# A change to a kernel

A Trainium2 kernel in raw Bass for eight cores. Each change is traced through the code before it is run; then its result is given, and at the end why.

## The inputs

From the reference program:

~~~python
kernel_name = 'mk_prb_d1_jaxref_1024_7a6278'
def setup_inputs(seed: int = 0):
    np.random.seed(seed)
    _w = jnp.asarray
    def _L0_attn_setup():
        import jax, jax.numpy as jnp
        import numpy as np
        LN_EPS = 1e-05
        key = jax.random.key(seed)
        ks = jax.random.split(key, 6)
        B, L, H, N = (4, 4096, 1024, 64)
        x = jax.random.normal(ks[0], (B, L, H), dtype=jnp.float32)
        gamma = jnp.ones((H,), dtype=jnp.float32)
        beta = jnp.zeros((H,), dtype=jnp.float32)
        LR = jax.random.normal(ks[1], (N,), dtype=jnp.float32)
        LI = jax.random.normal(ks[2], (N,), dtype=jnp.float32)
        CR = jax.random.normal(ks[3], (H, N), dtype=jnp.float32)
        CI = jax.random.normal(ks[4], (H, N), dtype=jnp.float32)
        D = jax.random.normal(ks[5], (H,), dtype=jnp.float32)
        return {'x': x, 'gamma': gamma, 'beta': beta, 'LR': LR, 'LI': LI, 'CR': CR, 'CI': CI, 'D': D}
    _L0_attn_in = _L0_attn_setup()
    def _L0_ffn_setup():
        import jax, jax.numpy as jnp
        import numpy as np
        B, S, H = (4, 2048, 1024)
        F = 4096
        E = 8
        JITTER_EPS = 0.01
        def _sparse_mixer_top2(scores, jitter_eps):
            vals, idx = jax.lax.top_k(scores, 2)
            neg_inf = -jnp.inf
            m1 = vals[:, :1]
            factor1 = jnp.maximum(jnp.abs(scores), m1)
            mask1 = (m1 - scores) / factor1 > 2 * jitter_eps
            p1 = jax.nn.softmax(jnp.where(mask1, neg_inf, scores), axis=-1)
            mult1 = jnp.take_along_axis(p1, idx[:, :1], axis=-1)[:, 0]
            m2 = vals[:, 1:2]
            factor2 = jnp.maximum(jnp.abs(scores), m2)
            mask2 = (m2 - scores) / factor2 > 2 * jitter_eps
            top1_onehot = jnp.arange(scores.shape[-1])[None, :] == idx[:, :1]
            s2 = jnp.where(top1_onehot, neg_inf, scores)
            p2 = jax.nn.softmax(jnp.where(mask2, neg_inf, s2), axis=-1)
            mult2 = jnp.take_along_axis(p2, idx[:, 1:2], axis=-1)[:, 0]
            return (mult1, mult2, idx)
        key = jax.random.key(seed)
        k0, k1, k2, k3, k4 = jax.random.split(key, 5)
        hidden_states = jax.random.normal(k0, (B, S, H), dtype=jnp.float32)
        gate_w = jax.random.normal(k1, (E, H), dtype=jnp.float32) * 0.02
        w1 = jax.random.normal(k2, (E, F, H), dtype=jnp.float32) * 0.02
        w2 = jax.random.normal(k3, (E, H, F), dtype=jnp.float32) * 0.02
        w3 = jax.random.normal(k4, (E, F, H), dtype=jnp.float32) * 0.02
        return {'hidden_states': hidden_states, 'gate_w': gate_w, 'w1': w1, 'w2': w2, 'w3': w3}
    _L0_ffn_in = _L0_ffn_setup()
    _d = {
        "L0_attn_x": _L0_attn_in["x"],
        "L0_attn_gamma": _L0_attn_in["gamma"],
        "L0_attn_beta": _L0_attn_in["beta"],
        "L0_attn_LR": _L0_attn_in["LR"],
        "L0_attn_LI": _L0_attn_in["LI"],
        "L0_attn_CR": _L0_attn_in["CR"],
        "L0_attn_CI": _L0_attn_in["CI"],
        "L0_attn_D": _L0_attn_in["D"],
        "L0_ffn_gate_w": _L0_ffn_in["gate_w"],
        "L0_ffn_w1": _L0_ffn_in["w1"],
        "L0_ffn_w2": _L0_ffn_in["w2"],
        "L0_ffn_w3": _L0_ffn_in["w3"],
    }
    _x0 = _d["L0_attn_x"]
    _d["L0_attn_x"] = jax.random.normal(jax.random.fold_in(jax.random.key(seed), 1), (1, 16384, 1024), dtype=_x0.dtype)
    del _x0
    return _d
~~~

## The kernel

This version passes the check below. Parts that the changes do not touch are left out, as marked.

~~~python
import math
import numpy as np
import concourse.bass as bass
import concourse.mybir as mybir
from concourse.bass_utils import run_bass_kernel_spmd
F32 = mybir.dt.float32
BF16 = mybir.dt.bfloat16
I32 = mybir.dt.int32
AF = mybir.ActivationFunctionType
OP = mybir.AluOpType
H = 1024
L = 16384
NCORE = 8
LC = L // NCORE
T = 128
NOWN = LC // T
NPRE = (L - LC) // T
# ... lines 18 to 29 stand in the diff
NF = F // 128
NBLK = 24
NSLOT = 40
EPS = 1e-5
JIT2 = 0.02
TWO_PI = float(np.float32(2.0 * math.pi))
TWO_PI_ERR = float(np.float64(TWO_PI) - 2.0 * math.pi)
# ... lines 37 to 43 stand in the diff
    for s in range(E * NSLOT):
        places += [s] * (1 if s % NSLOT < NF else DOWN_STEPS)
    steps, pe, act, ev = {}, {}, {}, {}
    at = 0
    pair_pe = []
    def put(name, n, least):
        nonlocal at
        while places[at] < least:
            at += 1
        steps.setdefault(places[at], []).append((name, n))
        at += 1
        return places[at - 1]
    total = 4 * NPAIR + 2 * NGRP
    done = 0
    groups = 0
    def group(g):
        for h in range(2):
            last_group = put("group", (g, h), pair_pe[8 * g + 7] + 1)
        return last_group
    for p in range(NPAIR):
        for k in range(4):
# ... lines 65 to 71 stand in the diff
            groups += 1
            done += 2
        pe.setdefault(here, []).append(("pair", p))
        pair_pe.append(here)
    group(groups)
    for h in range(2):
        put("affine", h, 0)
    for h in range(2):
        last = put("u", (0, h), 0)
    slot = last + 1
    y_slot = []
    for i in range(2 * NOWN + 1):
# ... lines 84 to 91 left out
        for name in ("prod_a", "prod_b", "prod_s"):
            last = put(name, i, slot + 1)
        if j + 1 < NOWN:
            put("state", i, 0)
            last = put("u", (j + 1, h), 0)
        slot = last if last % NSLOT >= NF else last + 1
    pool = {}
    for j in range(NOWN):
# ... lines 100 to 106 stand in the diff
            where, ready = (q, i), q * NSLOT + 2 * (i - 9) + 2
            if i >= NBLK:
                where, ready = (q + 1, i - NBLK), e
        pool.setdefault(where, []).append(j)
        assert j + 2 >= NOWN or ready + 2 <= y_slot[2 * (j + 2)], (j, ready, y_slot[2 * (j + 2)])
    assert slot < E * NSLOT
    return steps, pe, act, pool
def build_program():
    nc = bass.Bass("TRN2", target_bir_lowering=False)
    d_x = nc.dram_tensor("x_shift", [L, H], F32, kind="ExternalInput").ap()
    d_mask = nc.dram_tensor("mask_pre", [128, NPRE], F32, kind="ExternalInput").ap()
    d_gw = nc.dram_tensor("gate_wT", [H, E], F32, kind="ExternalInput").ap()
    d_w13 = nc.dram_tensor("w13", [E, 16, 128, 4096], F32, kind="ExternalInput").ap()
    d_w2 = nc.dram_tensor("w2", [E, 8, 128, 4096], F32, kind="ExternalInput").ap()
    d_cr = nc.dram_tensor("CR", [H, NST], F32, kind="ExternalInput").ap()
    d_ci = nc.dram_tensor("CI", [H, NST], F32, kind="ExternalInput").ap()
    d_gamma = nc.dram_tensor("gamma", [H], F32, kind="ExternalInput").ap()
    d_beta = nc.dram_tensor("beta", [H], F32, kind="ExternalInput").ap()
    d_D = nc.dram_tensor("Dvec", [H], F32, kind="ExternalInput").ap()
    d_lr = nc.dram_tensor("LR", [NST], F32, kind="ExternalInput").ap()
# ... lines 127 to 133 stand in the diff
    HTF = A("HTF", [128, 16 * CAP], F32)
# ... lines 135 to 141 stand in the diff
    SLOTI = A("SLOTI", [128, 2 * NOWN], I32)
    PASSI = A("PASSI", [128, 64], I32)
    XROW = A("XROW", [128, NX * 48], I32)
    LISTB = A("LISTB", [128, (E + NX) * NTT * 2], F32)
    ATAB = A("ATAB", [128, GRP * 128], BF16)
    FT = A("FT", [128, 8 * 128], BF16)
    TT = A("TT", [128, 3 * H], BF16)
    CC = A("CC", [128, 2 * H], BF16)
    GBB = A("GBB", [128, 2 * H], F32)
    SSB = A("SSB", [128, 3 * 512], F32)
    OWNS = A("OWNS", [128, 64], F32)
    PST = A("PST", [128, 64], F32)
    LAM = A("LAM", [128, 64], F32)
    MASKB = A("MASKB", [128, NPRE], BF16)
    KI32 = A("KI32", [128, 1], I32)
    WRK = A("WRK", [128, 4608], F32)
    RING = [RINGF[:, i * 2048:(i + 1) * 2048].bitcast(BF16) for i in range(8)]
    HT = HTF[:, :].bitcast(BF16)
# ... lines 160 to 166 stand in the diff
    C1, C2 = CC[:, 0:H], CC[:, H:2 * H]
    GB, BB = GBB[:, 0:H], GBB[:, H:2 * H]
    SB = [SSB[:, i * 512:(i + 1) * 512] for i in range(3)]
    R1, NB1, R2 = (OWNS[:, i * 16:(i + 1) * 16] for i in range(3))
    WB = WRK[:, :].bitcast(BF16)
    XP = [GB, BB, WRK[:, 0:H], WRK[:, H:2 * H]]
    NB = [WB[:, 4096 + i * H:4096 + (i + 1) * H] for i in range(4)]
    NR = [WB[:, i * H:(i + 1) * H] for i in range(2)]
    UB = [WB[:, 2048 + i * H:2048 + (i + 1) * H] for i in range(2)]
    PR = [WB[:, 4096 + i * 512:4096 + (i + 1) * 512] for i in range(4)]
    PQ = [WB[:, 6144 + i * 512:6144 + (i + 1) * 512] for i in range(2)]
    YT = [ATAB[:, :].bitcast(F32), WRK[:, 3584:4608]]
    RP = GBB[:, :]
    KF = GBB[:, 0:H]
    PTMP = WRK[:, 0:H]
# ... lines 182 to 188 stand in the diff
    GATEF = WRK[:, 4544:4608]
    ONEHOT, BEFORE, ONES = (ROUTEB[:, i * 128:(i + 1) * 128] for i in range(3))
    RSC = [RINGF[:, 7 * 2048 + i * 128:7 * 2048 + (i + 1) * 128] for i in range(16)]
    GATEC = RSC[10][:, 0:64]
# ... lines 193 to 199 left out
    PS = [nc.alloc_psum_tensor(f"PSF{i}", [128, 512], F32) for i in range(8)]
    PBT = PS[7][:, :].bitcast(BF16)
# ... lines 202 to 244 left out
        v.reduce_sum(per_tile(3), r3(RSC[4]), axis=mybir.AxisListType.X)
        v.reduce_max(per_tile(1), r3(RSC[8]), axis=mybir.AxisListType.X)
# ... lines 247 to 260 left out
        v.reduce_sum(per_tile(6), r3(RSC[4]), axis=mybir.AxisListType.X)
# ... lines 262 to 293 left out
            v.tensor_copy(SLOTI[:, k * NOWN:(k + 1) * NOWN], RSM[:, (8 + k) * 16:(9 + k) * 16])
        return v.drain()
    def o3(a):
        return a.rearrange("p (g o) -> p g o", o=1)
# ... lines 298 to 304 stand in the diff
        return v.drain()
    def pass_extra(v):
        n = RSM[:, 160:168]
        x = RSM[:, 168:176]
        tmp = RSM[:, 176:184]
        v.tensor_scalar(x, n, float(CAP), None, OP.is_gt)
        for i in range(NX):
            v.memset(RSC[9][:, i:i + 1], float(i))
# ... lines 313 to 321 left out
        cum, alt = RSC[0][:, 0:E], RSC[0][:, E:2 * E]
        v.tensor_copy(cum, x)
        v.drain()
        for step in (1, 2, 4):
# ... lines 326 to 328 left out
            cum, alt = alt, cum
        past, here = RSC[1][:, 0:NX * E], RSC[2][:, 0:NX * E]
# ... lines 331 to 338 left out
        en, xn_, nn = RSC[3][:, 0:NX], RSC[3][:, 8:8 + NX], RSC[3][:, 16:16 + NX]
        v.reduce_sum(o3(en), p3, axis=mybir.AxisListType.X)
# ... lines 341 to 345 left out
        v.reduce_sum(o3(nn), h3, axis=mybir.AxisListType.X)
        v.tensor_scalar(en, en, float(E - 1), None, OP.min)
        v.drain()
        start, off = RSC[3][:, 24:24 + NX], RSC[3][:, 32:32 + NX]
        v.tensor_tensor(start, order, xn_, OP.subtract)
        v.drain()
        v.tensor_scalar(start, start, float(CAP), float(CAP), OP.mult, OP.add)
        v.drain()
        v.tensor_sub(nn, nn, start)
# ... lines 355 to 369 stand in the diff
        v.tensor_tensor(rows, o3(en).broadcast_to([128, NX, 48]), per_pass(RSC[9][:, 16:64]), OP.mult)
        v.drain()
        v.tensor_tensor(rows, rows, per_pass(RSC[5][:, 0:48]), OP.add)
        v.drain()
        v.tensor_copy(XROW[:, :].rearrange("p (g c) -> p g c", c=48), rows)
        return v.drain()
    def inv_sqrt(v, y, val, bits, half, tmp, rounds):
        v.tensor_scalar(bits, val.bitcast(I32), 1, None, OP.arith_shift_right)
# ... lines 378 to 404 left out
    def double(v, tab, lo, hi, m, k):
        src, dst = tab[:, lo:lo + m], tab[:, hi:hi + m]
# ... lines 407 to 445 left out
    def advance(v, h, k, add):
        src, dst = SB[cur[h]], SB[cur[2]]
# ... lines 448 to 453 left out
    SEM_NAMES = (
# ... lines 455 to 460 left out
        "pre_in_0", "pre_in_1", "pre_in_2", "pre_in_3", "pre_st", "pre_x", "pre_mm", "grp", "gb_in",
        "nr_0", "nr_1", "u_rdy", "fwd_mm", "prod", "st_ev", "inv_mm", "y_ev", "y_add_0", "y_add_1",
        "base_out", "list_in", "row_0", "row_1", "row_2", "row_3", "row_4", "xt_tr", "xt_ev",
        "ring_0", "ring_1", "ring_2", "ring_3", "ring_4", "ring_5", "ring_6", "ring_7",
        "gu_mm", "silu", "gmul", "dn_mm", "dn_ev", "tail_mm", "tail_ev", "added",
        "adds_settled", "adds_done") + tuple("tail_%d" % q for q in range(E + NX)) \
        + tuple("list_%d" % q for q in range(E, E + NX)) + tuple("own_x_%d" % j for j in range(NOWN)) \
        + tuple("xn_st_%d" % j for j in range(NTT))
# ... lines 469 to 480 stand in the diff
        own = E * NBLK // 8
        n = b // 8 + 1
        return 16 * (n if n <= own else 2 * n - own)
    def ring_sem(b):
        return sm["ring_%d" % (b % 8)]
    def entry(eng, reg, col):
        eng.reg_load(reg, PASSI[0:1, col:col + 1])
# ... lines 488 to 494 stand in the diff
        for h in range(2):
            sp.dma_start(out=LAM[64 * h:64 * h + 64, 8:9], in_=d_lr.rearrange("(p one) -> p one", one=1),
                         allow_slow_non_contiguous=True).then_inc(sm["lam_in"], 16)
            sp.dma_start(out=LAM[64 * h:64 * h + 64, 9:10], in_=d_li.rearrange("(p one) -> p one", one=1),
                         allow_slow_non_contiguous=True).then_inc(sm["lam_in"], 16)
        sp.dma_start(out=GATEF.rearrange("p (hc e) -> p hc e", e=E),
                     in_=d_gw.rearrange("(hc p) e -> p hc e", p=128),
                     allow_slow_non_contiguous=True).then_inc(sm["gate_in"], 16)
        for j in range(NOWN):
            sp.dma_start(out=XOWN[j], in_=d_x[(NPRE + j) * T:(NPRE + j + 1) * T, :]).then_inc(sm["own_x_%d" % j], 16)
        c3 = CSTG.rearrange("p (hc n) -> p hc n", n=2 * NST)
        sp.dma_start(out=c3[:, :, 0:NST], in_=d_cr.rearrange("(hc p) n -> p hc n", p=128)).then_inc(sm["c_in"], 16)
        sp.dma_start(out=c3[:, :, NST:2 * NST],
                     in_=d_ci.rearrange("(hc p) n -> p hc n", p=128)).then_inc(sm["c_in"], 16)
        sp.dma_start(out=DROW, in_=d_D.unsqueeze(0)).then_inc(sm["c_in"], 16)
        sp.wait_ge(sm["empty_ids"], 1)
        sp.wait_ge(sm["empty_w"], 1)
        sp.dma_start(out=d_list.rearrange("(c s) w -> c (s w)", s=CAP), in_=EMPTY).then_inc(sm["empty_stored"], 16)
        for j in range(NOWN):
            sp.wait_ge(sm["own_x_%d" % j], 16)
            sp.dma_start(out=d_out[j * T:(j + 1) * T, :], in_=XOWN[j]).then_inc(sm["base_out"], 16)
        for j in range(NOWN):
            sp.wait_ge(sm["own_n"], j + 1)
# ... lines 518 to 527 stand in the diff
        for q in range(E):
            load_list(q, q * LSTR)
        sp.wait_ge(sm["tables"], 1)
        for c in range(NPRE):
            if c >= 4:
                sp.wait_ge(sm["pre_x"], c - 3)
            sp.dma_start(out=XP[c % 4], in_=d_x[c * T:(c + 1) * T, :]).then_inc(sm["pre_in_%d" % (c % 4)], 16)
        sp.wait_ge(sm["pre_x"], NPRE)
        sp.dma_start(out=GB, in_=d_gamma.unsqueeze(0).partition_broadcast(128)).then_inc(sm["gb_in"], 16)
        sp.dma_start(out=BB, in_=d_beta.unsqueeze(0).partition_broadcast(128)).then_inc(sm["gb_in"], 16)
        for j in range(NOWN):
            if j >= 2:
                sp.wait_ge(sm["u_rdy"], 2 * (j - 1))
            sp.dma_start(out=NR[j % 2], in_=d_xn[j * T:(j + 1) * T, :]).then_inc(sm["nr_%d" % (j % 2)], 16)
        sp.wait_ge(sm["extra_tab"], 1)
# ... lines 543 to 546 left out
        sp.wait_ge(sm["adds_done"], 1)
        sp.wait_ge(sm["base_out"], 16 * NOWN)
        for b in range(2):
            sp.wait_ge(sm["y_add_%d" % b], 16 * NOWN // 2)
        sp.wait_ge(sm["added"], 64 * E)
        sp.wait_ge(sm["adds_settled"], E)
    def gpsimd_prog(g):
# ... lines 554 to 564 left out
        for k in range(2):
            g.iota(ids[:, :, k, 0:1], [[T, NOWN], [1, 1]], base=0, channel_multiplier=1).then_inc(sm["token_ids"], 1)
# ... lines 567 to 569 left out
        g.iota(EMPTY.bitcast(I32).rearrange("p (a w) -> p a w", w=2)[:, :, 0:1],
               [[1, CAP], [0, 1]], base=LC, channel_multiplier=0).then_inc(sm["empty_ids"], 1)
        wide = g.alloc_register("wide")
        nx = g.alloc_register("extra_passes")
        def load_block(q, i, e):
            b = q * NBLK + i
            was, wi = (b - 8) // NBLK, (b - 8) % NBLK
# ... lines 577 to 583 stand in the diff
                return
            table = (d_w13 if i < 16 else d_w2).rearrange("e i p (h c) -> (e i p h) c", h=2)
            for h in range(2):
                c = (q - E) * 2 * NBLK + 2 * i + h
                g.indirect_dma_start(
                    out=RING[b % 8][:, h * 2048:(h + 1) * 2048], out_offset=None, in_=table,
                    in_offset=bass.IndirectOffsetOnAxis(ap=XROW[:, c:c + 1], axis=0)).then_inc(ring_sem(b), 16)
        def gather_rows(q):
            g.wait_ge(list_sem(q), 16 * E if q < E else 16)
# ... lines 593 to 610 stand in the diff
                add_tile(q, 4, sm["tail_%d" % q])
        def settle_adds(q):
            g.wait_ge(sm["added"], 64 * (q + 1))
            with g.If_ne(entry(g, wide, 28 + q), 0):
                g.wait_ge(sm["tail_%d" % q], 16)
            g.sem_inc(sm["adds_settled"], 1)
        own_added = [0]
        def add_ready(q, i):
            for j in POOL_STEPS.get((q, i), ()):
                g.wait_ge(sm["y_ev"], 2 * (j + 1))
                g.dma_start(out=d_out[j * T:(j + 1) * T, :], in_=YT[j % 2],
                            accum_op=OP.add).then_inc(sm["y_add_%d" % (j % 2)], 16)
                own_added[0] += 1
# ... lines 624 to 632 left out
        for k in range(2):
            for j in range(NOWN):
                g.indirect_dma_start(
                    out=d_list[:, :], out_offset=bass.IndirectOffsetOnAxis(
                        ap=SLOTI[:, k * NOWN + j:k * NOWN + j + 1], axis=0),
                    in_=ENTRY[:, j * 4 + k * 2:j * 4 + k * 2 + 2], in_offset=None).then_inc(sm["scattered"], 16)
        for b in range(NTT):
            g.wait_ge(sm["xn_st_%d" % b], 16 * len(range(b, NOWN, NTT)))
        g.wait_ge(sm["pad_stored"], 16 * NTT)
# ... lines 642 to 644 left out
        for q in range(E):
            for i in range(NBLK):
                add_ready(q, i)
# ... lines 648 to 652 left out
                    settle_own()
                    add_rows(q - 1)
                if i == 7 and q + 1 < E:
                    gather_rows(q + 1)
                if i == 12 and q > 0:
                    settle_adds(q - 1)
        add_ready(E, 0)
        add_ready(E, 4)
        settle_own()
        add_rows(E - 1)
        settle_adds(E - 1)
        def extra(g, i):
            gather_rows(E + i)
            for b in range(NBLK):
# ... lines 667 to 671 left out
    def scalar_prog(s):
        s.wait_ge(sm["angles"], 1)
        s.activation(FAF, FP, AF.Sin, bias=NPI, scale=TWO_PI / 256.0)
        s.activation(FBF, LK, AF.Sin, bias=NPI, scale=TWO_PI / 256.0).then_inc(sm["waves"], 1)
# ... lines 676 to 683 left out
        s.activation(IA, FAF, AF.Identity, scale=WCOL)
# ... lines 685 to 687 left out
        s.activation(IAN, IA, AF.Identity, scale=-1.0)
# ... lines 689 to 691 left out
        def normal(j):
            s.wait_ge(sm["own_st"], j // 8 + 1)
            if j >= NTT:
                s.wait_ge(sm["xn_st_%d" % (j % NTT)], 16 * (j // NTT))
            s.activation(ROWS[j % NTT], XOWN[j], AF.Identity, bias=NB1[:, j:j + 1],
                         scale=R1[:, j:j + 1]).then_inc(sm["own_n"], 1)
        for j in range(NOWN):
            for h in range(2):
# ... lines 700 to 703 left out
                s.activation(XTF[n % 4], PS[n % 4][:, :], AF.Identity).then_inc(sm["xtv"], 1)
# ... lines 705 to 708 left out
        for k in range(4):
            s.wait_ge(sm["pow_tr"], k + 1)
            s.activation(ATAB[:, k * 512:(k + 1) * 512], PS[k][:, :], AF.Identity).then_inc(sm["pow_ev"], 1)
        s.activation(A1T, PS[3][:, 384:512], AF.Identity).then_inc(sm["pow_ev"], 1)
# ... lines 713 to 716 left out
        for h in range(2):
            hs = slice(h * 512, (h + 1) * 512)
            s.wait_ge(sm["resp_mm"], h + 1)
            s.activation(T1[:, hs], PS[h][:, :], AF.Identity)
            s.activation(T4[:, hs], PS[h][:, :], AF.Identity)
            s.activation(T2[:, hs], PS[2 + h][:, :], AF.Identity)
            s.drain()
            s.activation(T4[0:1, hs], PS[2 + h][0:1, :], AF.Identity)
# ... lines 725 to 742 stand in the diff
                    if j >= 2:
# ... lines 744 to 755 stand in the diff
                    s.wait_ge(sm["gu_mm"], u + 1)
# ... lines 757 to 781 stand in the diff
            experts(s, E + i)
        in_order(s, nx, extra)
    def tensor_prog(t):
# ... lines 785 to 791 left out
        def score(n):
            t.wait_ge(sm["xtv"], n + 1)
            j = n // 2
            for k in range(4):
                hc = 4 * (n % 2) + k
                mm = t.matmul(PS[7][:, j * 8:(j + 1) * 8], XTF[n % 4][:, k * 128:(k + 1) * 128],
                              GATEC[:, hc * E:(hc + 1) * E], start=(hc == 0), stop=(hc == 7), skip_group_check=True)
            mm.then_inc(sm["sc_mm"], 1)
        for n in range(2 * NOWN):
# ... lines 801 to 804 left out
            for k in range(4):
                hc = 4 * h + k
# ... lines 807 to 812 left out
        for hc in range(8):
# ... lines 814 to 826 left out
        t.matmul(PS[7][:, 256:384], ONES, ONEHOT, start=True, stop=True,
                 skip_group_check=True).then_inc(sm["rank_mm"], 1)
# ... lines 829 to 831 left out
        for i in range(GRP):
            mm = t.matmul(PS[6][:, 256:256 + NGRP], ATAB[:, i * 128:(i + 1) * 128], masks[:, i, :],
                          start=(i == 0), stop=(i == GRP - 1), skip_group_check=True)
        mm.then_inc(sm["gm_mm"], 1)
        t.wait_ge(sm["lags"], 1)
        t.wait_ge(sm["cs_ev"], 1)
        for h in range(2):
            mm = t.matmul(PS[4 + h][:, :], LK, C1F[:, h * 512:(h + 1) * 512], start=True, stop=True)
        mm.then_inc(sm["taps_mm"], 1)
# ... lines 841 to 847 left out
        wide = t.alloc_register("wide")
        rows = t.alloc_register("rows")
        flips = [0]
        halves = [0]
        def flip_rows(t, q, k):
            n = q * NTT + k
            t.wait_ge(sm["row_%d" % k], 16 * (q + 1))
            if n > 0:
                t.wait_ge(sm["xt_ev"], n)
# ... lines 857 to 859 left out
        def inverse(i, flipped):
# ... lines 861 to 863 left out
            t.wait_ge(sm["xt_ev"], flipped)
# ... lines 865 to 869 left out
            t.matmul(PS[7][:, :], IB, PR[3], start=False, stop=True,
                     skip_group_check=True).then_inc(sm["inv_mm"], 1)
        def forward(i):
# ... lines 873 to 878 left out
            mm = t.matmul(PS[5][:, :], FB, u, start=True, stop=True, skip_group_check=True)
            if j + 1 < NOWN:
                mm = t.matmul(PS[6][:, :], A1T, u, start=True, stop=True, skip_group_check=True)
            mm.then_inc(sm["fwd_mm"], 1)
        def prefix_pair(p):
            for c in (2 * p, 2 * p + 1):
                g, i = c // GRP, c % GRP
                t.wait_ge(sm["pre_x"], c + 1)
# ... lines 887 to 889 left out
                for h in range(2):
                    mm = t.matmul(PS[4 + h][:, :], a, NB[c % 4][:, h * 512:(h + 1) * 512], start=(i == 0),
                                  stop=(i == GRP - 1), skip_group_check=True)
            mm.then_inc(sm["pre_mm"], 1)
        def between(slot, flipped):
            for step, n in PE_STEPS.get(slot, ()):
                if step == "pair":
                    prefix_pair(n)
                if step == "half":
                    if n > 0:
                        inverse(n - 1, flipped)
                    if n < 2 * NOWN:
                        forward(n)
# ... lines 903 to 928 stand in the diff
                    if done > 0:
                        t.wait_ge(sm["y_ev"], done)
                    flip_rows(t, q + 1, (f - 16) // 2)
                if q + 1 < E and f >= 16:
# ... lines 933 to 982 stand in the diff
            flip_rows(t, 0, k)
        t.wait_ge(sm["resp_ev"], 2)
        t.wait_ge(sm["gm_ev"], 1)
        for q in range(E):
            experts(t, q)
        def extra(t, i):
            t.wait_ge(sm["y_ev"], 2 * NOWN)
            for k in range(NTT):
# ... lines 991 to 993 left out
    def vector_prog(v):
# ... lines 995 to 1001 left out
        v.sem_inc(sm["empty_w"], 1)
# ... lines 1003 to 1073 left out
        for j in range(NOWN):
            v.wait_ge(sm["own_x_%d" % j], 16)
            at = (j % 16) * 12
# ... lines 1077 to 1129 left out
        v.tensor_copy(PST[:, 48:48 + NGRP], PS[6][:, 256:256 + NGRP]).then_inc(sm["gm_ev"], 1)
# ... lines 1131 to 1136 left out
        v.tensor_add(KF[0:1], KF[0:1], DROW)
        v.drain().then_inc(sm["taps"], 1)
        pass_extra(v).then_inc(sm["extra_tab"], 1)
        v.wait_ge(sm["resp_ev"], 2)
# ... lines 1141 to 1148 stand in the diff
                    w = 1 if step == "stat1" else 0
                    c = 2 * n + w
                    v.wait_ge(sm["pre_in_%d" % (c % 4)], 16 * (c // 4 + 1))
                    v.bn_stats(PST[:, 12 * w:12 * w + 6], XP[c % 4][:, 0:512])
                    v.bn_stats(PST[:, 12 * w + 6:12 * w + 12], XP[c % 4][:, 512:1024])
                    v.drain()
                if step == "stat2":
                    for w in range(2):
                        v.bn_aggr(PST[:, 24 + 2 * w:26 + 2 * w], PST[:, 12 * w:12 * w + 12])
# ... lines 1158 to 1163 left out
                if step == "stat3":
# ... lines 1165 to 1168 left out
                    if n >= 2:
                        v.wait_ge(sm["pre_x"], 2 * n - 2)
# ... lines 1171 to 1173 left out
                    v.drain().then_inc(sm["pre_st"], 1)
                if step == "group":
                    g, h = n
                    if h == 0:
                        rs = PST[:, 56:58]
                        v.wait_ge(sm["pre_mm"], 8 * (g + 1))
# ... lines 1180 to 1185 left out
                        if g == 0:
                            v.wait_ge(sm["pad_stored"], 16 * NTT)
                    advance(v, h, 11, PS[4 + h][:, :]).then_inc(sm["grp"], 1)
                if step == "affine":
# ... lines 1190 to 1192 left out
                    src, dst = SB[cur[n]], SB[cur[2]]
# ... lines 1194 to 1224 left out
        def experts(v, q):
            for f in range(NF):
                for c in range(2):
                    u = unit(q, f, c)
# ... lines 1229 to 1236 stand in the diff
                    between(q * NSLOT + f)
            for k in range(8):
                if q < E:
                    between(q * NSLOT + NF + k)
        for k in range(NTT):
# ... lines 1242 to 1259 left out
def kernel(L0_attn_x, L0_attn_gamma, L0_attn_beta, L0_attn_LR, L0_attn_LI,
           L0_attn_CR, L0_attn_CI, L0_attn_D, L0_ffn_gate_w, L0_ffn_w1,
           L0_ffn_w2, L0_ffn_w3):
    x = np.ascontiguousarray(np.asarray(L0_attn_x, dtype=np.float32)[0])
    gate_wT = np.ascontiguousarray(np.asarray(L0_ffn_gate_w, np.float32).T)
    w1 = np.asarray(L0_ffn_w1, np.float32).reshape(E, 16, 2, 128, 8, 128)
    w3 = np.asarray(L0_ffn_w3, np.float32).reshape(E, 16, 2, 128, 8, 128)
    w13 = np.empty((E, 16, 128, 2, 2, 8, 128), np.float32)
# ... lines 1268 to 1274 stand in the diff
        "CR": np.ascontiguousarray(np.asarray(L0_attn_CR, np.float32)),
        "CI": np.ascontiguousarray(np.asarray(L0_attn_CI, np.float32)),
        "gamma": np.asarray(L0_attn_gamma, np.float32),
        "beta": np.asarray(L0_attn_beta, np.float32),
        "Dvec": np.asarray(L0_attn_D, np.float32),
        "LR": np.asarray(L0_attn_LR, np.float32),
        "LI": np.asarray(L0_attn_LI, np.float32),
# ... lines 1282 to 1307 left out
~~~

## The check

Each version is built for the chip and then run in the instruction-level simulator with its race detector on. The run must end, and the outputs must be finite and agree with the reference within bounds. A version can fail by a data race, a semaphore race, a deadlock, NaN or inf, wrong values, a read of memory that it has not written, or a refusal by the build. The simulator fills memory that was never written with NaN and refuses most reads of bytes that still belong to an earlier tile.

## Change 1, to the kernel above

~~~diff
--- before.py
+++ after.py
@@ -18,12 +18,14 @@
 GRP = 16
 NGRP = NPRE // GRP
 NPAIR = NPRE // 2
-CAP = 640
+CAP = 576
 LSTR = 4 * CAP
-CHUNK = ((0, 256), (256, 384))
-WIDTHS = (480, 512, 528, 560)
-NTT = CAP // T
-NX = 6
+CHUNK = ((0, 256), (256, 320))
+MIDWIDTH = 544
+TILE_ROWS = (128, 128, 128, 128, 64)
+NTT = len(TILE_ROWS)
+FULL = 4 * T
+NX = 7
 NST = 64
 E = 8
 F = 4096
@@ -37,7 +39,7 @@
 HALF_PI = 0.5 * math.pi
 PI_C = float(np.float32(math.pi))
 MAGIC = float(0x5F3759DF)
-PRE_SPAN = 5 * E * 9
+PRE_SPAN = 350
 DOWN_STEPS = 5
 def plan():
     places = []
@@ -65,7 +67,8 @@
             at = max(at, done * PRE_SPAN // total)
             last = put("stat%d" % k, p, 0)
             done += 1
-        act.setdefault(last + 1, []).append(("norm", p))
+        act.setdefault(last + 1, []).append(("norm", 2 * p))
+        act.setdefault(last + 2, []).append(("norm", 2 * p + 1))
         here = last + 3
         if p > 0 and p % 8 == 0:
             here = max(here, group(groups) + 1)
@@ -100,7 +103,7 @@
         e = y_slot[2 * j + 1]
         q, r = e // NSLOT, e % NSLOT
         if r >= NF:
-            where, ready = (q + 1, (r - NF) // 4 * 4), e
+            where, ready = (q + 1, r - NF + 1), e
         else:
             i = r // 2 + 9
             i = 13 if i < 13 else i
@@ -127,7 +130,7 @@
     d_li = nc.dram_tensor("LI", [NST], F32, kind="ExternalInput").ap()
     d_out = nc.dram_tensor("out", [LC + CAP, H], F32, kind="ExternalOutput").ap()
     d_xn = nc.dram_tensor("xn_rows", [LC + CAP, H], BF16, kind="Internal").ap()
-    d_list = nc.dram_tensor("expert_lists", [E * LSTR, 2], F32, kind="Internal").ap()
+    d_list = nc.dram_tensor("expert_lists", [E * LSTR + CAP, 2], F32, kind="Internal").ap()
     DVE_STEPS, PE_STEPS, ACT_STEPS, POOL_STEPS = plan()
     A = nc.alloc_sbuf_tensor
     RINGF = A("RINGF", [128, 8 * 2048], F32)
@@ -135,7 +138,7 @@
     XTB = A("XTB", [128, 2 * 8 * CAP], BF16)
     ROWB = A("ROWB", [128, NTT * H], BF16)
     YBB = A("YBB", [128, NTT * H], F32)
-    SILT = A("SILT", [128, 2 * 384], BF16)
+    SILT = A("SILT", [128, 2 * 320], BF16)
     IDB = A("IDB", [128, 128], BF16)
     IDF = A("IDF", [128, 128], F32)
     ENTRY = A("ENTRY", [128, NOWN * 4], F32)
@@ -160,7 +163,8 @@
     XT = [XTB[:, 0:8 * CAP], XTB[:, 8 * CAP:16 * CAP]]
     ROWS = [ROWB[:, i * H:(i + 1) * H] for i in range(NTT)]
     YB = [YBB[:, i * H:(i + 1) * H] for i in range(NTT)]
-    XOWN = [HTF[:, i * H:(i + 1) * H] for i in range(10)] + YB + [XT[1][:, 0:2 * H].bitcast(F32)]
+    XOWN = [HTF[:, i * H:(i + 1) * H] for i in range(9)] + YB + [
+        XT[1][:, i * 2 * H:(i + 1) * 2 * H].bitcast(F32) for i in range(2)]
     XTF = [XT[0][:, i * H:(i + 1) * H].bitcast(F32) for i in range(4)]
     A1T, FA, FB, IA, IAN, IB, GP, GQ = (FT[:, i * 128:(i + 1) * 128] for i in range(8))
     T1, T2, T4 = (TT[:, i * H:(i + 1) * H] for i in range(3))
@@ -182,7 +186,7 @@
     C1F = WRK[:, H:2 * H]
     CSTG = SSB[:, 0:H]
     DROW = TT[0:1, 0:2 * H].bitcast(F32)
-    EMPTY = WRK[0:E * LSTR // CAP, 2048:2048 + 2 * CAP]
+    EMPTY = WRK[0:E * LSTR // CAP + 1, 2048:2048 + 2 * CAP]
     RSM = WRK[:, 3328:3712]
     ROUTEB = WRK[:, 3712:3904].bitcast(BF16)
     FAF, FBF, FP, LK, ONESF = (WRK[:, 3904 + i * 128:4032 + i * 128] for i in range(5))
@@ -298,7 +302,7 @@
     def pass_counts(v):
         n = RSM[:, 160:168]
         v.tensor_scalar(RSC[4][:, 0:8], n, float(CAP), None, OP.min)
-        v.tensor_scalar(RSC[4][:, 8:16], n, float(CAP - T), None, OP.is_gt)
+        v.tensor_scalar(RSC[4][:, 8:16], n, float(FULL), None, OP.is_gt)
         v.drain()
         v.tensor_copy(PASSI[:, 0:8], RSC[4][:, 0:8])
         v.tensor_copy(PASSI[:, 28:36], RSC[4][:, 8:16])
@@ -355,15 +359,13 @@
         v.tensor_scalar(off, start, 0.0, float(LSTR - CAP), OP.max, OP.min)
         v.drain()
         v.scalar_tensor_tensor(off, en, float(LSTR), off, OP.mult, OP.add)
-        v.tensor_scalar(RSC[4][:, 36:42], nn, float(CAP - T), None, OP.is_gt)
-        v.tensor_scalar(RSC[4][:, 8:14], nn, float(CAP), 0.0, OP.min, OP.max)
-        v.tensor_copy(RSC[4][:, 42:48], en)
-        v.drain()
-        v.tensor_copy(RSC[4][:, 48:54], off)
-        v.tensor_copy(RSC[4][:, 54:55], cum[:, E - 1:E])
-        v.drain()
-        v.tensor_copy(PASSI[:, 8:14], RSC[4][:, 8:14])
-        v.tensor_copy(PASSI[:, 36:55], RSC[4][:, 36:55])
+        v.tensor_scalar(RSC[4][:, 36:36 + NX], nn, float(FULL), None, OP.is_gt)
+        v.drain()
+        v.tensor_copy(RSC[4][:, 48:48 + NX], off)
+        v.tensor_copy(RSC[4][:, 56:57], cum[:, E - 1:E])
+        v.drain()
+        v.tensor_copy(PASSI[:, 36:36 + NX], RSC[4][:, 36:36 + NX])
+        v.tensor_copy(PASSI[:, 48:57], RSC[4][:, 48:57])
         def per_pass(a):
             return a.rearrange("p (o c) -> p o c", o=1).broadcast_to([128, NX, 48])
         rows = RINGF[:, 7 * 2048 + 6 * 128:7 * 2048 + 6 * 128 + NX * 48].rearrange("p (g c) -> p g c", c=48)
@@ -469,12 +471,16 @@
     sm = {n: nc.alloc_semaphore(n) for n in SEM_NAMES}
     def unit(q, f, c):
         return (q * NF + f) * 2 + c
-    def unit_bank(q, u):
-        return 2 * ((u + q) % 2)
-    def down(q, hh, t):
-        return q * 8 + hh * 4 + t
-    def down_bank(q, n):
-        return (n + 2 * (q % 2)) % 4
+    def unit_bank(u):
+        return 2 * (u % 2)
+    def down_pair(q, n, pair):
+        return q * 16 + 2 * n + pair + 1
+    def down_bank(qq, j):
+        return (3 * qq + j) % 4
+    def down_out(qq, k):
+        n = TILE_ROWS[k]
+        bank = PS[down_bank(qq, 0 if k == 4 else 1 + k // 2)]
+        return bank[0:n, (k % 2) * 256:(k % 2) * 256 + 256]
     def list_sem(q):
         return sm["list_in" if q < E else "list_%d" % q]
     def ring_full(b):
@@ -488,7 +494,7 @@
         return reg
     def in_order(eng, reg, body, i=0):
         if i < NX:
-            with eng.If_cmp(entry(eng, reg, 54), i, comp_op="IS_GT"):
+            with eng.If_cmp(entry(eng, reg, 56), i, comp_op="IS_GT"):
                 body(eng, i)
                 in_order(eng, reg, body, i + 1)
     def sync_prog(sp):
@@ -518,10 +524,11 @@
             sp.dma_start(out=d_xn[j * T:(j + 1) * T, :], in_=ROWS[j % NTT]).then_inc(sm["xn_st_%d" % (j % NTT)], 16)
         sp.wait_ge(sm["pad_zero"], 1)
         for t in range(NTT):
-            sp.dma_start(out=d_xn[LC + t * T:LC + (t + 1) * T, :],
-                         in_=SSB[:, 0:512].bitcast(BF16)).then_inc(sm["pad_stored"], 16)
+            n = TILE_ROWS[t]
+            sp.dma_start(out=d_xn[LC + t * T:LC + t * T + n, :],
+                         in_=SSB[0:n, 0:512].bitcast(BF16)).then_inc(sm["pad_stored"], 16)
         def load_list(q, row):
-            rows = d_list[row:row + CAP, :] if isinstance(row, int) else d_list[bass.ds(row, CAP), :]
+            rows = d_list[row:row + NTT * T, :] if isinstance(row, int) else d_list[bass.ds(row, NTT * T), :]
             sp.dma_start(out=LISTB[:, q * 2 * NTT:(q + 1) * 2 * NTT].rearrange("p (t w) -> p t w", w=2),
                          in_=rows.rearrange("(t p) w -> p t w", p=128)).then_inc(list_sem(q), 16)
         sp.wait_ge(sm["scattered"], 16 * 2 * NOWN)
@@ -577,7 +584,7 @@
             if b >= 8 and wi < 16:
                 g.wait_ge(sm["gu_mm"], unit(was, 2 * wi + 1, 1) + 1)
             elif b >= 8:
-                g.wait_ge(sm["dn_mm"], down(was, (wi - 16) // 4, 3) + 1)
+                g.wait_ge(sm["dn_mm"], down_pair(was, wi - 16, 1))
             if e is not None:
                 src = d_w13[e, i] if i < 16 else d_w2[e, i - 16]
                 g.dma_start(out=RING[b % 8], in_=src).then_inc(ring_sem(b), 16)
@@ -593,18 +600,20 @@
             if q > 0:
                 g.wait_ge(sm["xt_tr"], NTT * q)
             for t in range(NTT):
-                at = LISTB[:, (q * NTT + t) * 2:(q * NTT + t) * 2 + 1].bitcast(I32)
+                n = TILE_ROWS[t]
+                at = LISTB[0:n, (q * NTT + t) * 2:(q * NTT + t) * 2 + 1].bitcast(I32)
                 g.indirect_dma_start(
-                    out=ROWS[t], out_offset=None, in_=d_xn[:, :],
+                    out=ROWS[t][0:n, :], out_offset=None, in_=d_xn[:, :],
                     in_offset=bass.IndirectOffsetOnAxis(ap=at, axis=0)).then_inc(sm["row_%d" % t], 16)
         def add_tile(q, t, sem):
-            at = LISTB[:, (q * NTT + t) * 2:(q * NTT + t) * 2 + 1].bitcast(I32)
+            n = TILE_ROWS[t]
+            at = LISTB[0:n, (q * NTT + t) * 2:(q * NTT + t) * 2 + 1].bitcast(I32)
             g.indirect_dma_start(
                 out=d_out[:, :], out_offset=bass.IndirectOffsetOnAxis(ap=at, axis=0),
-                in_=YB[t], in_offset=None, compute_op=OP.add).then_inc(sem, 16)
+                in_=YB[t][0:n, :], in_offset=None, compute_op=OP.add).then_inc(sem, 16)
         def add_rows(q):
-            g.wait_ge(sm["dn_ev"], 8 * (q + 1))
-            g.wait_ge(sm["tail_ev"], 2 * (q + 1))
+            g.wait_ge(sm["dn_ev"], 16 * (q + 1))
+            g.wait_ge(sm["tail_ev"], 4 * (q + 1))
             for t in range(4):
                 add_tile(q, t, sm["added"])
             with g.If_ne(entry(g, wide, 28 + q), 0):
@@ -725,18 +734,16 @@
             s.activation(T2[0:1, hs], PS[h][0:1, :], AF.Identity, scale=0.0)
             s.drain().then_inc(sm["resp_ev"], 1)
         s.wait_ge(sm["pass_tab"], 1)
-        wide = s.alloc_register("wide")
         nx = s.alloc_register("extra_passes")
         def between(slot):
             for step, n in ACT_STEPS.get(slot, ()):
                 if step == "norm":
-                    s.wait_ge(sm["pre_st"], n + 1)
-                    for c in (2 * n, 2 * n + 1):
-                        if c >= 4:
-                            s.wait_ge(sm["pre_mm"], c // 2 - 1)
-                        k = c % 4
-                        s.activation(NB[k], XP[k], AF.Identity, bias=PST[:, 44 + k:45 + k],
-                                     scale=PST[:, 40 + k:41 + k]).then_inc(sm["pre_x"], 1)
+                    s.wait_ge(sm["pre_st"], n // 2 + 1)
+                    if n >= 4:
+                        s.wait_ge(sm["pre_mm"], n // 2 - 1)
+                    k = n % 4
+                    s.activation(NB[k], XP[k], AF.Identity, bias=PST[:, 44 + k:45 + k],
+                                 scale=PST[:, 40 + k:41 + k]).then_inc(sm["pre_x"], 1)
                 if step == "y":
                     j, h = n // 2, n % 2
                     s.wait_ge(sm["inv_mm"], n + 1)
@@ -744,12 +751,12 @@
                         s.wait_ge(sm["y_add_%d" % (j % 2)], 16 * (j // 2))
                     s.activation(YT[j % 2][:, h * 512:(h + 1) * 512], PS[7][:, :],
                                  AF.Identity).then_inc(sm["y_ev"], 1)
-        def weigh(q, hh, t, src):
-            w = (q * NTT + t) * 2 + 1
-            return s.activation(YB[t][:, hh * 512:(hh + 1) * 512], src[:, :], AF.Identity,
-                                scale=LISTB[:, w:w + 1])
+        def weigh(q, qq, k):
+            n = TILE_ROWS[k]
+            w = (q * NTT + k) * 2 + 1
+            return s.activation(YB[k][0:n, qq * 256:(qq + 1) * 256], down_out(qq, k), AF.Identity,
+                                scale=LISTB[0:n, w:w + 1])
         def experts(s, q):
-            entry(s, wide, 28 + q)
             for f in range(NF):
                 for c in range(2):
                     u = unit(q, f, c)
@@ -757,25 +764,24 @@
                     if u >= 2:
                         s.wait_ge(sm["gmul"], u - 1)
                     n = CHUNK[c][1]
-                    s.activation(SILT[:, (u % 2) * 384:(u % 2) * 384 + n], PS[unit_bank(q, u)][:, 0:n],
+                    s.activation(SILT[:, (u % 2) * 320:(u % 2) * 320 + n], PS[unit_bank(u)][:, 0:n],
                                  AF.Silu).then_inc(sm["silu"], 1)
                 if q < E:
                     between(q * NSLOT + f)
             s.wait_ge(list_sem(q), 16 * E if q < E else 16)
             if q > 0:
                 s.wait_ge(sm["adds_settled"], q)
-            for hh in range(2):
-                with s.If_ne(wide, 0):
-                    s.wait_ge(sm["tail_mm"], 2 * q + hh + 1)
-                    weigh(q, hh, 4, PS[down_bank(q, hh * 5)]).then_inc(sm["tail_ev"], 1)
-                with s.Else():
-                    s.sem_inc(sm["tail_ev"], 1)
-                for t in range(4):
-                    d = down(q, hh, t)
-                    s.wait_ge(sm["dn_mm"], d + 1)
-                    weigh(q, hh, t, PS[down_bank(q, hh * 5 + 1 + t)]).then_inc(sm["dn_ev"], 1)
-                    if q < E:
-                        between(q * NSLOT + NF + hh * 4 + t)
+            for n in range(8):
+                qq = n // 2
+                if n % 2 == 1:
+                    s.wait_ge(sm["tail_mm"], 4 * q + qq + 1)
+                    weigh(q, qq, 4).then_inc(sm["tail_ev"], 1)
+                    for pair in range(2):
+                        s.wait_ge(sm["dn_mm"], down_pair(q, n, pair))
+                        for k in (2 * pair, 2 * pair + 1):
+                            weigh(q, qq, k).then_inc(sm["dn_ev"], 1)
+                if q < E:
+                    between(q * NSLOT + NF + n)
         for q in range(E):
             experts(s, q)
         def extra(s, i):
@@ -903,26 +909,41 @@
         inverses = []
         for slot in range(E * NSLOT):
             inverses.append(sum(1 for k in range(slot) for step, n in PE_STEPS.get(k, ()) if step == "half" and n > 0))
-        def gate_up(q, width):
-            xt = XT[q % 2]
+        def gate_up_unit(q, f, c, n):
+            b = q * NBLK + f // 2
+            u = unit(q, f, c)
+            o = CHUNK[c][0]
+            for m in range(2):
+                for hc in range(8):
+                    w = ((f % 2) * 16 + m * 8 + hc) * 128
+                    mm = t.matmul(PS[unit_bank(u) + m][:, 0:n], RING[b % 8][:, w:w + 128],
+                                  XT[q % 2][:, hc * CAP + o:hc * CAP + o + n],
+                                  start=(hc == 0), stop=(hc == 7), skip_group_check=True)
+            return mm
+        def gate_up(q):
             for f in range(NF):
                 b = q * NBLK + f // 2
                 if f % 2 == 0:
                     t.wait_ge(ring_sem(b), ring_full(b))
-                for c, (o, n) in enumerate(CHUNK):
+                for c in range(2):
                     u = unit(q, f, c)
-                    n = min(n, width - o)
                     if u >= 2:
                         t.wait_ge(sm["gmul"], u - 1)
-                    if q > 0 and f == 0:
-                        t.wait_ge(sm["dn_ev"], 8 * q - (2 if c == 0 else 0))
-                    for m in range(2):
-                        for hc in range(8):
-                            w = ((f % 2) * 16 + m * 8 + hc) * 128
-                            mm = t.matmul(PS[unit_bank(q, u) + m][:, 0:n], RING[b % 8][:, w:w + 128],
-                                          xt[:, hc * CAP + o:hc * CAP + o + n],
-                                          start=(hc == 0), stop=(hc == 7), skip_group_check=True)
-                    mm.then_inc(sm["gu_mm"], 1)
+                    if q > 0 and f == 0 and c == 0:
+                        t.wait_ge(sm["tail_ev"], 4 * q)
+                        t.wait_ge(sm["dn_ev"], 16 * q - 4)
+                    if q > 0 and f == 0 and c == 1:
+                        t.wait_ge(sm["dn_ev"], 16 * q)
+                    if c == 0 or q >= E:
+                        gate_up_unit(q, f, c, CHUNK[c][1]).then_inc(sm["gu_mm"], 1)
+                        continue
+                    with t.If_cmp(rows, FULL, comp_op="IS_LE"):
+                        gate_up_unit(q, f, c, FULL - CHUNK[c][0]).then_inc(sm["gu_mm"], 1)
+                    with t.Else():
+                        with t.If_cmp(rows, MIDWIDTH, comp_op="IS_LE"):
+                            gate_up_unit(q, f, c, MIDWIDTH - CHUNK[c][0]).then_inc(sm["gu_mm"], 1)
+                        with t.Else():
+                            gate_up_unit(q, f, c, CHUNK[c][1]).then_inc(sm["gu_mm"], 1)
                 flipped = NTT * (q + 1)
                 if q + 1 < E and f in (16, 18, 20, 22, 24):
                     done = inverses[q * NSLOT + f]
@@ -933,50 +954,59 @@
                     flipped += min((f - 16) // 2 + 1, NTT)
                 if q < E:
                     between(q * NSLOT + f, flipped)
-        def fitting(q, widths):
-            if not widths:
-                gate_up(q, CAP)
-                return
-            with t.If_cmp(rows, widths[0], comp_op="IS_LE"):
-                gate_up(q, widths[0])
-            with t.Else():
-                fitting(q, widths[1:])
+        def project(q, n, k):
+            b = q * NBLK + 16 + n
+            rows_k = TILE_ROWS[k]
+            for i in range(16):
+                f = (n % 2) * 16 + i
+                opens = f == 0 and k % 2 == 0
+                mm = t.matmul(down_out(n // 2, k), HT[:, f * CAP + k * T:f * CAP + k * T + rows_k],
+                              RING[b % 8][:, i * 256:(i + 1) * 256],
+                              start=opens, stop=(f == NF - 1), skip_group_check=True)
+            return mm
+        def short_tile(q, n):
+            if n % 2 == 0:
+                project(q, n, 4)
+            else:
+                project(q, n, 4).then_inc(sm["tail_mm"], 1)
+        def down_projection(q):
+            flipped = NTT * (q + 2 if q + 1 < E else q + 1)
+            for n in range(8):
+                b = q * NBLK + 16 + n
+                qq = n // 2
+                t.wait_ge(ring_sem(b), ring_full(b))
+                if n == 0:
+                    t.wait_ge(sm["gmul"], unit(q, NF - 1, 0) + 1)
+                if n == 1:
+                    t.wait_ge(sm["gmul"], unit(q, NF - 1, 1) + 1)
+                if n % 2 == 0 and qq >= 2:
+                    t.wait_ge(sm["dn_ev"], 16 * q + 4 * (qq - 1))
+                if q < E:
+                    with t.If_ne(wide, 0):
+                        short_tile(q, n)
+                    if n % 2 == 1:
+                        with t.Else():
+                            t.sem_inc(sm["tail_mm"], 1)
+                else:
+                    short_tile(q, n)
+                for pair in range(2):
+                    if n == 0 and pair == 1:
+                        t.wait_ge(sm["gmul"], unit(q, NF - 1, 1) + 1)
+                    if n % 2 == 0 and qq >= 1 and pair == 0:
+                        t.wait_ge(sm["tail_ev"], 4 * q + qq)
+                    if n % 2 == 0 and qq >= 1 and pair == 1:
+                        t.wait_ge(sm["dn_ev"], 16 * q + 4 * (qq - 1) + 2)
+                    project(q, n, 2 * pair)
+                    project(q, n, 2 * pair + 1).then_inc(sm["dn_mm"], 1)
+                if q < E:
+                    between(q * NSLOT + NF + n, flipped)
         def experts(t, q):
-            entry(t, wide, 28 + q)
-            entry(t, rows, q)
+            if q < E:
+                entry(t, wide, 28 + q)
+                entry(t, rows, q)
             t.wait_ge(sm["xt_ev"], NTT * (q + 1))
-            fitting(q, WIDTHS if q < E else ())
-            flipped = NTT * (q + 2 if q + 1 < E else q + 1)
-            def project(hh, k, first):
-                dst = PS[down_bank(q, hh * 5 + (0 if k == 4 else 1 + k))]
-                if first and hh == 0:
-                    t.wait_ge(sm["gmul"], unit(q, NF - 1, 0) + 1)
-                for f in range(NF):
-                    b = q * NBLK + 16 + hh * 4 + f // 8
-                    if first and f % 8 == 0:
-                        t.wait_ge(ring_sem(b), ring_full(b))
-                    if first and hh == 0 and f == NF - 1:
-                        t.wait_ge(sm["gmul"], unit(q, NF - 1, 1) + 1)
-                    mm = t.matmul(dst[:, :], HT[:, f * CAP + k * T:f * CAP + (k + 1) * T],
-                                  RING[b % 8][:, (f % 8) * 512:(f % 8 + 1) * 512],
-                                  start=(f == 0), stop=(f == NF - 1), skip_group_check=True)
-                return mm
-            for hh in range(2):
-                if hh == 1:
-                    t.wait_ge(sm["dn_ev"], down(q, 0, 0) + 1)
-                with t.If_ne(wide, 0):
-                    project(hh, 4, True).then_inc(sm["tail_mm"], 1)
-                with t.Else():
-                    t.sem_inc(sm["tail_mm"], 1)
-                for k in range(4):
-                    n = hh * 5 + 1 + k
-                    if n == 4 or n == 9:
-                        t.wait_ge(sm["tail_ev"], 2 * q + hh + 1)
-                    elif n > 5:
-                        t.wait_ge(sm["dn_ev"], down(q, (n - 4) // 5, (n - 4) % 5 - 1) + 1)
-                    project(hh, k, k == 0).then_inc(sm["dn_mm"], 1)
-                    if q < E:
-                        between(q * NSLOT + NF + hh * 4 + k, flipped)
+            gate_up(q)
+            down_projection(q)
         for k in range(NTT):
             if k == 0:
                 t.wait_ge(sm["entries"], 1)
@@ -1141,8 +1171,9 @@
         v.drain().then_inc(sm["tables"], 1)
         def take_rows(q, k):
             v.wait_ge(sm["xt_tr"], q * NTT + k + 1)
-            dst = XT[q % 2].rearrange("p (hc n) -> p hc n", n=CAP)[:, :, k * T:(k + 1) * T]
-            v.tensor_copy(dst, PBT[:, 0:1024].rearrange("p (hc n) -> p hc n", n=T)).then_inc(sm["xt_ev"], 1)
+            n = TILE_ROWS[k]
+            dst = XT[q % 2].rearrange("p (hc n) -> p hc n", n=CAP)[:, :, k * T:k * T + n]
+            v.tensor_copy(dst, PBT[:, 0:1024].rearrange("p (hc n) -> p hc n", n=T)[:, :, 0:n]).then_inc(sm["xt_ev"], 1)
         def between(slot):
             for step, n in DVE_STEPS.get(slot, ()):
                 if step in ("stat0", "stat1"):
@@ -1229,8 +1260,8 @@
                     v.wait_ge(sm["silu"], u + 1)
                     o, n = CHUNK[c]
                     v.tensor_mul(HT[:, f * CAP + o:f * CAP + o + n],
-                                 SILT[:, (u % 2) * 384:(u % 2) * 384 + n],
-                                 PS[unit_bank(q, u) + 1][:, 0:n]).then_inc(sm["gmul"], 1)
+                                 SILT[:, (u % 2) * 320:(u % 2) * 320 + n],
+                                 PS[unit_bank(u) + 1][:, 0:n]).then_inc(sm["gmul"], 1)
                 if q + 1 < E and f in (16, 18, 20, 22, 24):
                     take_rows(q + 1, (f - 16) // 2)
                 if q < E:
@@ -1268,7 +1299,7 @@
     w13[:, :, :, :, 0] = w1.transpose(0, 1, 5, 2, 4, 3)
     w13[:, :, :, :, 1] = w3.transpose(0, 1, 5, 2, 4, 3)
     w13 = w13.reshape(E, 16, 128, 4096)
-    w2 = np.asarray(L0_ffn_w2, np.float32).reshape(E, 2, 512, 4, 8, 128)
+    w2 = np.asarray(L0_ffn_w2, np.float32).reshape(E, 4, 256, 2, 16, 128)
     w2 = np.ascontiguousarray(w2.transpose(0, 1, 3, 5, 4, 2)).reshape(E, 8, 128, 4096)
     com = {
         "gate_wT": gate_wT, "w13": w13, "w2": w2,
~~~

### Trace

1. Hunks in order.
- Constants: CAP 576, CHUNK (256, 320), TILE_ROWS, FULL 512, NX 7, PRE_SPAN 350.
- plan(): one "norm" per 128-row chunk; Pool key for a y that ends in a down slot becomes `(q + 1, r - NF + 1)`.
- Buffers: d_list gains CAP rows, SILT shrinks, XOWN is remapped, EMPTY has 33 partitions.
- pass_counts and pass_extra: FULL threshold, offsets at PASSI 48.., pass count at 56.
- unit_bank and down_bank are rewritten and down_out is new; pad stores and list loads use 64-row tiles and 640 list rows.
- Pool: load_block waits, 64-row gather and add, counts dn_ev 16 and tail_ev 4 per expert.
- Act: per-chunk norm, weigh by 256 columns. PE: gate_up widths inside each unit, down projection by w2 block. DVE: take_rows and mul widths. Host: w2 layout.

2. Storage. HTF holds 16*576 = 9216 floats, 9 XOWN tiles; 5 YB and 2 in XT[1] make 16. XT[1] has 4608 bf16 against 4096 used, and XTF uses 4096 of XT[0]. EMPTY ends at 2048+1152 = 3200, below RSM at 3328. d_list is 18432+576 = 19008 = 33*576 rows. The highest offset is 7*2304+1728 = 17856, plus 640 = 18496, inside the initialised rows. Nothing is uninitialised here.

3. Are seven extra passes enough? Each expert needs floor((n-1)/576) extras and the n sum to 4096. Seven experts at 577 use 4039, so the maximum is 7. Rows scratch is 336 floats from 768 to 1104, before RSC[9] at 1152. PASSI 36:43, 48:55 and 56 are disjoint. Old columns 8:14 had one printed reader, `entry(t, rows, q)`, now limited to q < E. The offset reader on SP is left out.

4. PSUM banks in the down phase, (3qq+j)%4: qq0 uses 0,1,2; qq1 uses 3,0,1; qq2 uses 2,3,0; qq3 uses 1,2,3. At n=0 the tail takes bank 0 and pair 0 bank 1 after gmul of unit (31,0); pair 1 takes bank 2 after gmul of (31,1). At n=2 pair 0 reuses bank 0 after `tail_ev` 4q+1, pair 1 reuses bank 1 after dn_ev 16q+2. At n=4 the tail reuses bank 2 after dn_ev 16q+4, pair 0 bank 3 after tail_ev 4q+2, pair 1 bank 0 after 16q+6. At n=6 the waits are 16q+8, 4q+3 and 16q+10. Next gate_up takes banks 0,1 after 4 more tails and dn_ev 16q-4, then 2,3 after 16q. Each reuse has its wait.

5. Does the second half of a bank accumulate on old data? `opens = f == 0 and k % 2 == 0`. The Trainium skill's PSUM page says first_mm clears the bits of the whole bank in the written quadrants, so k=1 with start False overwrites columns 256:512 first and adds afterwards. Both k=0 and k=1 cover 128 partitions. The tail's clear covers quadrants 0 and 1, all that it writes. That closes it.

6. Non-wide tail: Act still reads down_out(qq, 4). Bank 0 and bank 3 hold gate-up results, banks 2 and 1 hold earlier pair results, and Act has waited for their matmuls. Later PE writes wait on tail_ev. YB[4] receives junk, but add_tile(q, 4) is inside If_ne wide.

7. w2 becomes (E, qq, half, p, 16, 256), so block n = 2qq+half carries `f = (n % 2) * 16 + i`. dn_mm rises 2 per n, 16 per expert, and down_pair(q, n, 1) = 16q+2n+2. HT for tail f=16..31 is read at n=1, after gmul of (31,1). All agree.

8. Can the split norm block DVE? stat1 of pair p+2 needs chunk 2p+5, which needs pre_x 2p+2, Act slot last_p+2. It lies at least six places after last_p, hence at slot last_p+1 or later. Act may run one slot past a waiting DVE: in gate slots, units of d+1 need only gmul from slot d. No cycle.

9. Pool keys. Are all keys produced by plan() also consumed? Keys (q, i) with q < E are visited by `for i in range(NBLK)`. For q = E only `add_ready(E, 0)` and `add_ready(E, 4)` exist, and no hunk changes them. The old expression gave 0 or 4 only; the new one gives 1 to 8. So the place of the last y decides.

10. Running plan(): the last stat has done = 235, 235*350//238 = 345. Place 345 is expert 4, local 57, down slot 37, slot 197; pair_pe = 200. Groups land at 201, 202, affine 203, 204, u 205, 206; slot = 207. Each gate half takes five places: halves 0..4 at 207, 213, 219, 225, 231. Down slots hold five steps, so halves 5..12 stand at 232..239. Then 245, 251, 257, 263, 269; half 18 at 272 up to half 25 at 279; then 285, 291, 297, 303. Half 30 is at 309 with products 310, 311, 312, so slot 312 for half 31, products 313, and half 32 at 313.

11. Half 32 runs inverse(31), which gives the last y. Slot 313 is expert 7, r = 33. If Act takes it in that slot the key is (8, 2); one slot later it is (8, 3). Only e = 315 would give (8, 4). The lines that set y_slot from slot are left out. Half 30 gives j=14 at about 309: key (7, 23), or (8, 0) from 310 on, both consumed.

12. Consequence for (8, 2) or (8, 3): the DMA for j=15 is never issued. y_add_1 gets 7*16 = 112, while SP ends with `sp.wait_ge(sm["y_add_%d" % b], 16 * NOWN // 2)`, 128. That wait is never met. With the old key, r - NF = 1 or 2 gave (8, 0), which was served.

13. Banks, counts and layouts close. The remaining fault is the dropped Pool key: unless y trails its half by exactly two slots, the final own-row add is lost and the SP wait on y_add_1 should stand for ever. The forecast is a hang, on every schedule, with some doubt left by the unprinted offset.

Verdict before the run: it deadlocks (chance of passing: 20 in 100).

### Result

The version failed with a data race.

~~~text
RaceCondition: Single-core race (core 0)
READ(WRK) without proper synchronization with prior op WRITE(WRK) that updates pre_in_3 to 96, but this READ only waited on pre_in_3 >= 80. The prior op is SDMA packets on HWDGE queue of SP (qSPDynamicHW) engines 0,1,2,3,4,5,6,7,8,9,10,11,12,13,14,15 (#93 on engine 0).
Prior Instruction I-196 :  SP DMACopy out=[dt.float32@WRK_set+1024:[[4608, 128], [1, 1024]]] in=[dt.float32@x_shift_set+3014656:[[1024, 128], [1, 1024]]] queue=qSPDynamicHW mode=Copy oob_is_err=True cce_op=AluOpType.bypass single_packet=False ant_dge_precooked=True  update:S[pre_in_3]+=16
Current Instruction I-2909 : ACT Activation out=[dt.bfloat16@WRK_set+7168:[[9216, 128], [1, 1024]]] in=[dt.float32@WRK_set+1024:[[4608, 128], [1, 1024]], dt.float32@PST_set+47:[[64, 128], [1, 1]], dt.float32@PST_set+43:[[64, 128], [1, 1]], 0] func=ActivationFunctionType.Identity  update:S[pre_x]++1
~~~

## Trying a fix

Offset 3014656 is chunk 23 (row 2944), the pre_in_3 write to 96; SP issues it at pre_x >= 20. The read that has seen only 80 is norm 19 of the same XP[3]. In plan(), group 0 jumps `at` to places 62 and 63. Pair 9 then takes places 64 to 67 and pair 10 68 to 71, so both end in slot 39. The split lines give slot 40 norms 18 and 20, slot 41 norms 19 and 21. Act counts norm 20 as the twentieth pre_x, and chunk 23 may overwrite XP[3] before norm 19 reads it. The new `("norm", 2 * p)` placement set this off. A repair that leaves the SP and PE counts as they are must keep norms in chunk order, which these counts assume. Separately, the Pool keys of step 9 can be lost: every key at E needs a consumer.

~~~diff
--- before.py
+++ after.py
@@ -68,5 +68,5 @@
             last = put("stat%d" % k, p, 0)
             done += 1
-        act.setdefault(last + 1, []).append(("norm", 2 * p))
+        act.setdefault(max([last + 1, *act]), []).append(("norm", 2 * p))
         act.setdefault(last + 2, []).append(("norm", 2 * p + 1))
         here = last + 3
@@ -666,6 +666,6 @@
                 if i == 12 and q > 0:
                     settle_adds(q - 1)
-        add_ready(E, 0)
-        add_ready(E, 4)
+        for i in range(NSLOT - NF + 1):
+            add_ready(E, i)
         settle_own()
         add_rows(E - 1)
~~~

The largest key so far is the slot of the previous odd norm, never above the present last + 2. Norms 18 to 21 therefore run in order, and pre_x again names the chunk. Delaying norm 20 to slot 41 stays ahead of PE pair 10 at slot 42. The Pool loop serves keys 0 to 8 at E, all that plan() can form there. Remaining risks are a wait cycle after another group jump and faults in the tail or extra passes that the race hid. Chance of passing: 66 in 100.

The patched version failed with a data race.

~~~text
RaceCondition: Single-core race (core 0)
READ(out) without proper synchronization with prior op WRITE(out) that updates added to 352, but this READ only waited on added >= 320. Both are SDMA packets (numbered per (queue, engine) ring, over the whole run, in the order their producers registered them): prior is packet #247 on SWDGE queue 0 (qPoolDynamic) engine 0; current is packets on SWDGE queue 0 (qPoolDynamic) engines 0,1,2,3,4,5,6,7,8,9,10,11,12,13,14,15 (#256 on engine 0): one is a single packet on engine 0 and the other is sprayed over several engines, of which that one is not known to move, alone, the bytes both touch, so no ri [cut]
[cut]
~~~

### A second try, on top of the first

The first race is gone and another, which it hid, shows. An add brings `added` to 352 = 16 * 22: with four counted adds per expert it is expert 5's tile 1, issued by add_rows(5) in the Pool loop of q = 6. The reader has seen only 320 = 64 * 5, that is settle_adds(4); settle_adds(5) comes at i == 12. The reader's line is cut; it is likely an own-row add of add_ready, which reads and writes the same rows of `out`. Before change 1 a y from a down slot had key 0 or 4, or 13 and up from gate slots. The line `r - NF + 1` also gives 5 to 8, likely past the unprinted step of add_rows and before step 12. A repair must keep these keys at 4 or below, where settle_own still separates them from add_rows.

~~~diff
--- before.py
+++ after.py
@@ -104,5 +104,5 @@
         q, r = e // NSLOT, e % NSLOT
         if r >= NF:
-            where, ready = (q + 1, r - NF + 1), e
+            where, ready = (q + 1, min(r - NF + 1, 4)), e
         else:
             i = r // 2 + 9
~~~

Keys 1 to 4 precede add_rows as the old key 4 did, and later y tiles are merely awaited at step 4 in the order of j. Waiting there should close no cycle: the down blocks of the previous expert are loaded already, and old key 4 covered the same slots up to r = 39. The loop at E serves every key. The risk is the unprinted step of add_rows, inferred to be 4 or later, and faults in the last expert or extra passes. Chance of passing: 77 in 100.

The patched version passed the check.

The run confirms that neither race remains, on the simulator only, not on a chip. Chunk order in `pre_x` is restored. The cap puts the adds before `add_rows`, but "must keep these keys at 4 or below" is unproven: that step is unprinted and the try guessed it. Pool may be held at step 4 longer than needed for adds that had keys 5 to 8, losing part of the finer Pool placement. "13 and up from gate slots" omits `i - NBLK`, key 0 for r = 30 and 31. The loop at E was not tested alone.

## Why change 1 failed

A counting semaphore names a chunk only while the chunks finish in order; that follows from the waits in the code. Before the change, one entry issued both norms of a pair, so pairs that shared a slot kept their order. By the code a chip would be harmed too: the buffer can be overwritten before its norm reads it, and the `c + 1` wait of PE can pass before `NB[3]` is written.

The second fault has its own rule. The Trainium skill's page on DMA says that an accumulating DMA reads its destination and writes it later, with nothing holding the bytes between, so a second accumulate on those bytes has to wait for the first one's semaphore. `settle_adds` supplies such a wait, and `settle_own`, whose body is not printed, appears to supply the other. The old rounding by `// 4 * 4` presumably kept the down-slot adds outside the span between `add_rows` and `settle_adds`. That the unsettled reader was such an add is inferred: its line in the message is cut. The run that passed after only these keys were capped supports it.

The trace in hindsight. Step 8 failed. It asked only "Can the split norm block DVE?" and closed with "No cycle". It never tested whether `pre_x`, which SP and PE read as a chunk number, still counts the chunks in order. Step 10 already used five steps per down slot; running the same placement for pairs 9 and 10 would have shown both ending in one slot.

Step 9 asked whether each Pool key is consumed, and noted that the new expression gives 1 to 8. It did not ask what stands between those steps and `settle_adds` at `i == 12`. Comparing each key with the place of `add_rows` would have raised the question of the second race, although that place is not printed.

The lost key of steps 9 to 12 recounts correctly: with the last half at slot 313, (8, 2) or (8, 3) is likely, and neither had a consumer. That hang was never run, since a race came first and the patched version serves keys 0 to 8 at E. Step 13 ranked it as the outcome "on every schedule" with the norm order unexamined, and its claim that the counts close was false, since `pre_x` no longer counted chunks in order.

To carry over. When a step that raises a counting semaphore is split over schedule slots, list the resulting order where two items end in the same slot. Then check that each waiter's count still means the item it reads or overwrites. When an accumulating DMA moves to another step, check also which other adds to the same rows are still unsettled there.
